# A change to a kernel

A Trainium2 kernel in raw Bass. Each change is traced through the code before it is run; then its result is given, and at the end why.

## The inputs

From the reference program:

~~~python
kernel_name = 'mk_adj_preln_d2_adj_r2_13f6dd'
~~~

The reference program's inputs, by name, type and shape:

~~~text
x: float32 [2048, 512]
adj: float32 [2048, 2048]
L0_gnn_adj_scaling_factor: float32 []
L0_gnn_weight: float32 [512, 512]
L0_gnn_wgt_alpha: float32 []
L0_gnn_act_alpha: float32 []
L0_gnn_act_alpha2: float32 []
~~~

## The kernel

This version passes the check below. Parts that the changes do not touch are left out, as marked.

~~~python
import numpy as np
import concourse.bass as bass
from concourse import mybir
from contextlib import ExitStack
P = 128
N = 2048
D = 512
T = N // P
KD = D // P
W = N // 2
# ... lines 11 to 29 stand in the diff
    ds = bass.ds
    ctx = ExitStack()
    with ctx:
        def sb(name, cols, dt=f32):
            return ctx.enter_context(nc.sbuf_tensor(name, [P, cols], dt))
        def pb(name, cols, dt=f32):
            return ctx.enter_context(nc.psum_tensor(name, [P, cols], dt))
        def sem(name):
            return ctx.enter_context(nc.semaphore(name))
        at = sb("at", T * PAIR, f16)
        feat = sb("feat", T * D)
        featp = feat[:, :].bitcast(f16)
        small = sb("small", T * D, f16)
        a_in = sb("a_in", 4 * W)
        zp = a_in[:, :].bitcast(f16)
# ... lines 45 to 51 stand in the diff
        scal = sb("scal", 4)
# ... lines 53 to 59 stand in the diff
        pause = sb("pause", 1)
        var = sb("var", 2 * T)
        inv = sb("inv", 2 * T)
        nt1 = sb("nt1", 2 * T)
        nt2 = sb("nt2", 2 * T)
        rowsum = sb("rowsum", UNITS)
        mask = sb("mask", T)
        rd = sb("rd", T)
        shift = sb("shift", T)
        cz = sb("cz", T)
        wstat = sb("wstat", 4)
        colp = sb("colp", UNITS * B)
        late_shift = sb("late_shift", T)
        cols = sb("cols", T)
        def late(tile, off, cols, dt):
            v = at[:, tile * PAIR + off:tile * PAIR + off + cols * (2 if dt == f32 else 1)]
            return v.bitcast(f32) if dt == f32 else v
        w_raw = late(14, 0, KD * D, f32)
        w_int = late(13, 0, KD * D, f16)
        hq = [late(13, 2048 + 1024 * k, 2 * D, f16) for k in range(2)]
        xq = [late(12, 2048 * k, 2 * D, f32) for k in range(2)]
        sq = [late(11, 2048 * k, 2 * D, f32) for k in range(2)]
        hT = [late(10, 1024 * k, 2 * D, f16) for k in range(2)]
        ps_a = pb("ps_a", 2 * D)
        ps_b = pb("ps_b", 2 * D)
        ps_p = pb("ps_p", 2 * D)
        ps_h = pb("ps_h", D)
        ps_m = pb("ps_m", D)
# ... lines 88 to 99 stand in the diff
            return ps_p[:, (r % 2) * D:(r % 2 + 1) * D]
        scal_in = sem("scal_in")
# ... lines 102 to 114 stand in the diff
        wst_ps = sem("wst_ps")
        w_scaled = sem("w_scaled")
        w_ready = sem("w_ready")
# ... lines 118 to 131 stand in the diff
        athi = sem("athi")
        atlo = sem("atlo")
        prod_done = sem("prod_done")
# ... lines 135 to 137 left out
        late_ready = sem("late_ready")
# ... lines 139 to 141 left out
        slo = sem("slo")
# ... lines 143 to 149 left out
        x_tiles = x.rearrange("(t p) d -> p t d", p=P)
        out_tiles = out.rearrange("(t p) d -> p t d", p=P)
# ... lines 152 to 169 stand in the diff
            return split[:, (2 * k + lo) * W:(2 * k + lo + 1) * W]
        def at_half(r, lo, h):
            return at[:, r * PAIR + lo * N + h * W:r * PAIR + lo * N + (h + 1) * W]
        def at_block(r, lo, j):
            return at[:, ds(r * PAIR + lo * N + j * P, P)]
        def at_across(h, lo, j):
            return at4[:, B * h:B * (h + 1), lo, j * P:(j + 1) * P]
        def g_part(t, lo):
            return featp[:, ds(t * 2 * D + lo * D, D)]
        def z_part(j, lo):
            if j < B:
# ... lines 181 to 195 stand in the diff
                  .then_inc(arr_sem(u), 16)
            def rows_again(u):
                sp.wait_ge(turned, before(u) + 1)
                sp.wait_ge(rs_done, before(u) + 1)
                rows(u)
            def store_x1(t):
                sp.wait_ge(x1_ready, t + 1)
# ... lines 203 to 227 stand in the diff
            for k in range(4):
                for t in range(4 * k, 4 * k + 4):
                    sp.wait_ge(x1_stored[t], 16)
                sp.dma_start(feat3[:, 4 * k:4 * k + 4, :], out_tiles[:, 4 * k:4 * k + 4, :]).then_inc(x1_back[k], 16)
            for t in range(T):
                sp.wait_ge(y_out, t + 1)
                sp.dma_start(out_tiles[:, t:t + 1, :], feat3[:, t:t + 1, :]).then_inc(out_stored, 16)
            sp.wait_ge(out_stored, 16 * T)
        @block.gpsimd
        def _(pool):
            nc.gpsimd.memset(mean_of[:, :], 1.0 / P).then_inc(consts, 1)
            nc.gpsimd.memset(ident32[:, :], 0.0).then_inc(consts, 1)
            pool.wait_ge(consts, 2)
            nc.gpsimd.affine_select(out=ident32[:, :], in_=ident32[:, :], compare_op=ALU.not_equal, fill=1.0,
# ... lines 242 to 274 stand in the diff
                  .then_inc(athi, 1)
            def normalise(n):
                if 2 * n in GROUPS:
                    act.wait_ge(shift_ready, GROUPS.index(2 * n) + 1)
                if n >= 2:
                    act.wait_ge(hq_ready, n - 1)
                for t in (2 * n, 2 * n + 1):
                    last = nc.scalar.activation(xq[n % 2][:, (t % 2) * D:(t % 2 + 1) * D], feat[:, t * D:(t + 1) * D],
                                                ACT.Relu, bias=shift[:, t:t + 1], scale=rd[:, t:t + 1])
                last.then_inc(xn_ready, 1)
# ... lines 285 to 350 stand in the diff
                act.wait_ge(x1_stored[t], 16)
                act.wait_ge(gt_ready, t + 1)
# ... lines 353 to 360 stand in the diff
                    act.wait_ge(half_used, used(v - 2))
                nc.scalar.activation(part(v % 2, 0), sum_in(v), ACT.Copy).then_inc(shi, 1)
# ... lines 363 to 389 stand in the diff
                z_hi(t)
        @block.vector
        def _(dve):
            count = [0]
            def link(ins, fill=None):
                ins.then_inc(chain, 1)
                count[0] += 1
# ... lines 397 to 412 stand in the diff
                if t % 2 == 0:
                    dve.wait_ge(x_in[t // 2], 16)
                return nc.vector.bn_stats(stats(t), feat[:, t * D:(t + 1) * D])
            def aggr(n, fill=None):
                for t in (2 * n, 2 * n + 1):
                    last = nc.vector.bn_aggr(mv[:, 2 * t:2 * t + 2], stats(t))
# ... lines 419 to 457 stand in the diff
                                               at_half(u // 2, 0, u % 2), ALU.mult, ALU.subtract).then_inc(atlo, 1)
            for k in range(KD):
                if k % 2 == 0:
                    dve.wait_ge(w_in[k // 2], 16)
                last = nc.vector.bn_stats(st[:, 6 * k:6 * k + 6], w_raw[:, k * D:(k + 1) * D])
            link(last)
            nc.vector.bn_aggr(wstat[:, 0:2], st[:, 0:6 * KD]).then_inc(wst_ready, 1)
            bn(0)
            dve.wait_ge(wst_ready, 1)
            dve.wait_ge(wst_ps, 1)
            link(nc.vector.tensor_tensor(wstat[:, 2:3], wstat[:, 0:1], ps_m[:, 0:1], ALU.subtract))
            nc.vector.scalar_tensor_tensor(wstat[:, 3:4], wstat[:, 2:3], wstat[:, 2:3], wstat[:, 1:2],
# ... lines 470 to 532 stand in the diff
                nc.vector.scalar_tensor_tensor(xr, l0_bank(r), c_out, xr, ALU.mult, ALU.add).then_inc(x1_ready, 1)
# ... lines 534 to 554 stand in the diff
                link(nc.vector.scalar_tensor_tensor(rd[:, a:b], inv[:, T + a:T + b], SG, inv[:, a:b],
# ... lines 556 to 579 stand in the diff
                                        ALU.subtract).then_inc(g_ready, 1)
            def sum_unit(v):
# ... lines 582 to 588 stand in the diff
                    link(last)
                    diag = u[:, (j % B) * P:(j % B + 1) * P]
                    last = nc.vector.scalar_tensor_tensor(diag, ident[:, :], 2 * SA, diag, ALU.mult, ALU.add)
                last.then_inc(sum_ready, 1)
            def sum_lo(v):
                dve.wait_ge(shi, v + 1)
                nc.vector.tensor_tensor(part(v % 2, 1), sum_in(v), part(v % 2, 0), ALU.subtract).then_inc(slo, 1)
            def z_lo(t):
# ... lines 597 to 630 stand in the diff
                    sum_unit(v + 1)
                sum_lo(v)
            for t in range(B, T):
                z_lo(t)
            for t in range(T):
# ... lines 636 to 638 left out
                nc.vector.scalar_tensor_tensor(xr, BANK[t % 2], 1.0 / (SA * SZ), xr, ALU.mult, ALU.add)\
                  .then_inc(y_out, 1)
        @block.tensor
        def _(pe):
            pe.wait_ge(consts, 4)
            for n, col in enumerate((0, 3)):
                pe.wait_ge(wst_ready, n + 1)
                nc.tensor.matmul(ps_m[:, n:n + 1], mean_of[:, :], wstat[:, col:col + 1], start=True, stop=True)\
# ... lines 647 to 673 stand in the diff
                last.then_inc(hT_ps, 1)
            def turn(u):
# ... lines 676 to 683 stand in the diff
                last.then_inc(turned, 1)
            def layer0(r, js):
                if js[0] == 0:
                    if 2 <= r < 14:
                        pe.wait_ge(x1_ready, r - 1)
                    pe.wait_ge(atlo, 2 * r + 2)
                for j in js:
                    if r == 0 and j % 2 == 0:
                        pe.wait_ge(sq_ready, j // 2 + 1)
                    for lo in range(2):
                        last = nc.tensor.matmul(l0_bank(r), at_block(r, lo, j), small[:, j * D:(j + 1) * D],
# ... lines 695 to 752 stand in the diff
                                pe.wait_ge(atlo, UNITS)
                            if t >= 4:
# ... lines 755 to 757 left out
                    for lo, g_lo in ((0, 0), (0, 1), (1, 0)):
                        last = nc.tensor.matmul(BANK[t], part(k, lo)[:, t * P:(t + 1) * P], g_part(j, g_lo),
                                                start=(first and lo + g_lo == 0), stop=False)
                last.then_inc(half_used, 1)
            def second_last(h, k, j, v):
                pe.wait_ge(slo, v + 1)
                if h == 0:
                    pe.wait_ge(g_ready, j + 1)
                for t in range(B):
# ... lines 767 to 769 left out
                    last.then_inc(z_ps, 1)
# ... lines 771 to 781 left out
            def third(c, n, first):
                t = 2 * c + n
                if first:
                    pe.wait_ge(z_ready, B + n + 1)
# ... lines 786 to 793 left out
                last.then_inc(y_done, 1)
# ... lines 795 to 816 left out
~~~

## The check

Each version is built for the chip and then run in the instruction-level simulator with its race detector on. The run must end, and the outputs must be finite and agree with the reference within bounds. A version can fail by a data race, a semaphore race, a deadlock, NaN or inf, wrong values, a read of memory that it has not written, or a refusal by the build. The simulator fills memory that was never written with NaN and refuses most reads of bytes that still belong to an earlier tile.

## Change 1, to the kernel above

~~~diff
--- before.py
+++ after.py
@@ -11,19 +11,18 @@
 B = W // P
 UNITS = 2 * T
 PAIR = 2 * N
-RING = 6
-EARLY = 6
-AHEAD = 14
+RING = 4
+AHEAD = 12
 ACT_LEVELS = 2 ** 4 - 1
 WGT_LEVELS = 2 ** 3 - 1
 SA = 256.0
 SG = 256.0
 SZ = 32.0
-GROUPS = (0, 2, 6, 10, T)
-LATE_GROUPS = (0, 13, 15, T)
+GROUPS = (0, 2, 4, 8, 12, T)
+LATE_GROUPS = (0, 13, T)
+LATE_SUMS = (2, 3)
 MAGIC = 1.5 * 2.0 ** 23
 EPS = 1e-5
-ACT_COPIES = 4
 def gnn_kernel(nc, x, adj, adj_scale, weight, wgt_alpha, act_alpha, act_alpha2, out):
     f32, f16 = mybir.dt.float32, mybir.dt.float16
     ALU, ACT, AXIS = mybir.AluOpType, mybir.ActivationFunctionType, mybir.AxisListType
@@ -45,7 +44,6 @@
         split = sb("split", 2 * 2 * W, f16)
         splitf = split[:, :].bitcast(f32)
         tmp = sb("tmp", 2 * D)
-        junk = tmp[:, 0:D].bitcast(f16)
         ident = sb("ident", P, f16)
         ident32 = sb("ident32", P)
         mean_of = sb("mean_of", P)
@@ -53,7 +51,7 @@
         rec = sb("rec", 4)
         cst = sb("cst", 8)
         c_act, c_sup, c_out, c_wgt = cst[:, 0:1], cst[:, 1:2], cst[:, 2:3], cst[:, 3:4]
-        pos_magic, b_wgt = cst[:, 4:5], cst[:, 5:6]
+        b_wgt = cst[:, 4:5]
         st = sb("st", 8 * 6)
         mv = sb("mv", T * 2)
         mv3 = mv[:, :].rearrange("p (t two) -> p t two", two=2)
@@ -88,12 +86,12 @@
         BANK = [ps_a[:, 0:D], ps_a[:, D:2 * D], ps_b[:, 0:D], ps_b[:, D:2 * D], ps_h[:, :], ps_m[:, :],
                 ps_p[:, 0:D], ps_p[:, D:2 * D]]
         def turn_bank(u):
-            return ps_a if u < EARLY or u % 2 == 0 else ps_b
+            return ps_p if u < 2 else ps_b if u % 2 == 0 else ps_a
         def turn_before(u):
-            return u if u <= EARLY else u - 1
+            return 0 if u in (0, 2) else u - 1 if u > 3 else 1 if u == 1 else 0
         hT_ps_bank = [ps_h[:, :].bitcast(f16), ps_m[:, :].bitcast(f16)]
-        def sup_bank(t):
-            return ps_b[:, (t % 2) * D:(t % 2 + 1) * D]
+        def sup_banks(m):
+            return ps_b if m % 2 == 0 else ps_a
         def l0_bank(r):
             if r >= 14:
                 return (ps_h, ps_m)[r - 14][:, :]
@@ -102,13 +100,13 @@
         w_in = [sem("w_in0"), sem("w_in1")]
         x_in = [sem(f"x_in{n}") for n in range(T // 2)]
         a_arr = [sem(f"a_arr{k}") for k in range(AHEAD)]
+        s_pre = [sem(f"s_pre{k}") for k in range(2)]
         s_arr = [sem(f"s_arr{k}") for k in range(4)]
         x1_stored = [sem(f"x1_stored{t}") for t in range(T)]
         x1_back = [sem(f"x1_back{k}") for k in range(4)]
         out_stored = sem("out_stored")
         consts = sem("consts")
         chain = sem("chain")
-        magic_set = sem("magic_set")
         var_ready = sem("var_ready")
         sd_ready = sem("sd_ready")
         wst_ready = sem("wst_ready")
@@ -118,14 +116,12 @@
         c_wgt_ready = sem("c_wgt_ready")
         shift_ready = sem("shift_ready")
         xn_ready = sem("xn_ready")
-        xq_ready = sem("xq_ready")
         hq_ready = sem("hq_ready")
         hT_ps = sem("hT_ps")
         hT_ready = sem("hT_ready")
-        hT_moved = sem("hT_moved")
         sup_ps = sem("sup_ps")
         sup_out = sem("sup_out")
-        sup_clamped = sem("sup_clamped")
+        sup_rounded = sem("sup_rounded")
         sq_ready = sem("sq_ready")
         turned = sem("turned")
         rs_done = sem("rs_done")
@@ -152,18 +148,22 @@
         feat3 = feat[:, :].rearrange("p (t d) -> p t d", d=D)
         at4 = at[:, :].rearrange("p (r two i) -> p r two i", two=2, i=N)
         def unit_in(u):
-            if EARLY <= u < AHEAD:
-                tile = (15, 9, 8, 7)[(u - EARLY) // 2]
-                return late(tile, u % 2 * 2 * W, W, f32)
-            k = u % RING if u < EARLY else (u - AHEAD) % RING
-            return a_in[:, k * W:(k + 1) * W] if k < 4 else splitf[:, (k - 4) * W:(k - 3) * W]
+            if RING <= u < AHEAD:
+                return late((9, 8, 7, 15)[(u - RING) // 2], u % 2 * 2 * W, W, f32)
+            return a_in[:, (u % RING) * W:(u % RING + 1) * W]
         def before(u):
             return u - AHEAD if u < AHEAD + RING else u - RING
-        SLOT = (2, 3, 0, 1)
-        LAST_USER = [max(u for u in range(AHEAD, UNITS) if (u - AHEAD) % RING == k) for k in SLOT]
         def sum_in(v):
-            k = SLOT[v % 4]
+            if v == 0:
+                return splitf[:, W:2 * W]
+            if v == 1:
+                return tmp[:, :]
+            k = (v - 2) % 4
             return a_in[:, k * W:(k + 1) * W]
+        def sum_arrival(v):
+            return s_pre[v] if v < 2 else s_arr[(v - 2) % 4]
+        def sum_arrivals(v):
+            return 16 if v < 2 else 16 * ((v - 2) // 4 + 1)
         def used(v):
             return v - v // T + 1
         def part(k, lo):
@@ -181,15 +181,14 @@
                 return small[:, (2 * j + lo) * D:(2 * j + lo + 1) * D]
             return zp[:, (2 * (j - B) + lo) * D:(2 * (j - B) + lo + 1) * D]
         def arr_sem(u):
-            return a_arr[u] if u < AHEAD else a_arr[(u - AHEAD) % RING]
+            return a_arr[u] if u < AHEAD else a_arr[u % RING]
+        TURNS = {r: [2 * r + 4, 2 * r + 5] for r in range(4, T - 2)}
+        TURNS.update({1: [4, 5, 6], 2: [7, 8], 3: [9, 10, 11]})
         def arrivals(u):
             return 16 if u < AHEAD else 16 * ((u - AHEAD) // RING + 2)
         @block.sync
         def _(sp):
-            for h in range(2):
-                sp.dma_start(w_raw[:, 2 * h * D:2 * (h + 1) * D].rearrange("p (k d) -> p k d", d=D),
-                             weight.rearrange("(k p) d -> p k d", p=P)[:, 2 * h:2 * h + 2, :]).then_inc(w_in[h], 16)
-            for n in range(T // 2):
+            def load_x(n):
                 sp.dma_start(feat3[:, 2 * n:2 * n + 2, :], x_tiles[:, 2 * n:2 * n + 2, :]).then_inc(x_in[n], 16)
             def rows(u):
                 sp.dma_start(unit_in(u), adj[(u // 2) * P:(u // 2 + 1) * P, (u % 2) * W:(u % 2 + 1) * W])\
@@ -203,25 +202,34 @@
                 sp.dma_start(out_tiles[:, t:t + 1, :], feat3[:, t:t + 1, :]).then_inc(x1_stored[t], 16)
             def sums(v):
                 h, j = v // T, v % T
-                sp.dma_start(sum_in(v), adj[j * P:(j + 1) * P, h * W:(h + 1) * W]).then_inc(s_arr[v % 4], 16)
-            def first_sums(v, last_user):
-                sp.wait_ge(turned, last_user + 1)
-                sp.wait_ge(rs_done, last_user + 1)
-                sums(v)
-            for u in range(AHEAD):
+                sp.dma_start(sum_in(v), adj[j * P:(j + 1) * P, h * W:(h + 1) * W]).then_inc(sum_arrival(v), 16)
+            for h in range(2):
+                sp.dma_start(w_raw[:, 2 * h * D:2 * (h + 1) * D].rearrange("p (k d) -> p k d", d=D),
+                             weight.rearrange("(k p) d -> p k d", p=P)[:, 2 * h:2 * h + 2, :]).then_inc(w_in[h], 16)
+            for n in range(4):
+                load_x(n)
+            rows(0)
+            rows(1)
+            for n in range(4, T // 2):
+                load_x(n)
+            for u in range(2, AHEAD):
                 rows(u)
+            sums(0)
+            sums(1)
             for u in range(AHEAD, UNITS):
                 rows_again(u)
-                if u % 2 and u >= 17:
-                    store_x1((u - 17) // 2)
-            for t in range(8, 12):
-                store_x1(t)
-            for v in range(4):
-                first_sums(v, LAST_USER[v])
+                if u % 2 and u >= 13:
+                    store_x1((u - 13) // 2)
+            store_x1(10)
+            for v in range(2, 6):
+                sp.wait_ge(turned, UNITS - 6 + v + 1)
+                sp.wait_ge(rs_done, UNITS - 6 + v + 1)
+                sums(v)
+            store_x1(11)
             store_x1(12)
-            for v in range(4, UNITS):
-                if v in (4, 5, 6):
-                    store_x1(v + 9)
+            for v in range(6, UNITS):
+                if v in (6, 7, 8):
+                    store_x1(v + 7)
                 sp.wait_ge(slo, v - 3)
                 sums(v)
             sp.wait_ge(z_ps, 2 * B)
@@ -242,33 +250,21 @@
                                     base=0, pattern=[[-1, P]], channel_multiplier=1).then_inc(consts, 1)
             pool.wait_ge(consts, 3)
             nc.gpsimd.tensor_copy(ident[:, :], ident32[:, :]).then_inc(consts, 1)
-            def rows_out(n):
-                pool.wait_ge(xq_ready, n + 1)
-                if n >= 2:
-                    pool.wait_ge(hT_ps, n - 1)
-                nc.gpsimd.tensor_scalar(hq[n % 2], xq[n % 2], -MAGIC, 1.0, ALU.add, ALU.mult).then_inc(hq_ready, 1)
-            def support_out(m):
-                pool.wait_ge(sup_clamped, m + 1)
-                nc.gpsimd.tensor_scalar(small[:, 2 * m * D:2 * (m + 1) * D], sq[m % 2], -MAGIC, 1.0,
-                                        ALU.add, ALU.mult).then_inc(sq_ready, 1)
-            for n in range(T // 2):
-                rows_out(n)
-                if n >= 3:
-                    support_out(n - 3)
-            for m in range(T // 2 - 3, T // 2):
-                support_out(m)
         @block.scalar
         def _(act):
-            for n, v in enumerate((adj_scale, wgt_alpha, act_alpha, act_alpha2)):
+            for n, v in ((2, act_alpha), (1, wgt_alpha), (3, act_alpha2), (0, adj_scale)):
                 act.dma_start(scal[:, n:n + 1], v.partition_broadcast(P)).then_inc(scal_in, 16)
             def root(n, a, b):
                 act.wait_ge(var_ready, n)
                 nc.scalar.activation(nt1[:, a:b], var[:, a:b], ACT.Sqrt).then_inc(sd_ready, 1)
+            def group_root(g):
+                root(g + 1, GROUPS[g] + (g > 0), GROUPS[g + 1] + 1)
+            def late_sqrt(g):
+                root(6 + g, 0 if g == 0 else T + LATE_GROUPS[g], T + LATE_GROUPS[g + 1])
             def row_sum(u):
                 act.wait_ge(arr_sem(u), arrivals(u))
-                if u:
-                    act.wait_ge(rs_done, u)
-                nc.scalar.activation(junk, unit_in(u), ACT.Copy, accum_out=rowsum[:, u:u + 1]).then_inc(rs_done, 1)
+                act.wait_ge(turned, u + 1)
+                nc.scalar.activation(unit_in(u), unit_in(u), ACT.Copy, accum_out=rowsum[:, u:u + 1]).then_inc(rs_done, 1)
             def hi_turned(u):
                 act.wait_ge(turned, u + 1)
                 nc.scalar.activation(at_half(u // 2, 0, u % 2), turn_bank(u)[:, :], ACT.Copy, scale=SA)\
@@ -285,66 +281,23 @@
             def copy_transposes(m):
                 act.wait_ge(hT_ps, m + 1)
                 if m >= 2:
-                    act.wait_ge(sup_ps, 2 * (m - 1))
-                nc.scalar.activation(hT[m % 2], hT_ps_bank[m % 2], ACT.Copy).then_inc(hT_ready, 1)
+                    act.wait_ge(sup_ps, m - 1)
+                nc.scalar.activation(hT[m % 2], hT_ps_bank[m % 2], ACT.Relu, scale=-1.0).then_inc(hT_ready, 1)
             def scale_support(m):
-                for t in (2 * m, 2 * m + 1):
-                    act.wait_ge(sup_ps, t + 1)
-                    if m >= 2:
-                        act.wait_ge(sq_ready, m - 1)
-                    nc.scalar.activation(sq[m % 2][:, (t % 2) * D:(t % 2 + 1) * D], sup_bank(t), ACT.Identity,
-                                         bias=pos_magic, scale=c_sup).then_inc(sup_out, 1)
-            def group_root(g):
-                root(g + 1, GROUPS[g] + (g > 0), GROUPS[g + 1] + 1)
-            act.wait_ge(magic_set, 1)
-            group_root(0)
-            normalise(0)
-            act.wait_ge(c_wgt_ready, 1)
-            for h in range(2):
+                act.wait_ge(sup_ps, m + 1)
+                if m >= 2:
+                    act.wait_ge(sup_rounded, m - 1)
+                nc.scalar.activation(sq[m % 2], sup_banks(m)[:, :], ACT.Relu, scale=c_sup).then_inc(sup_out, 1)
+            def scale_weights(h):
+                act.wait_ge(c_wgt_ready, 1)
                 half = w_raw[:, 2 * h * D:2 * (h + 1) * D]
                 nc.scalar.activation(half, half, ACT.Identity, bias=b_wgt, scale=c_wgt).then_inc(w_scaled, 1)
-                if h == 0:
-                    group_root(1)
-            copy_transposes(0)
-            normalise(1)
-            normalise(2)
-            group_root(2)
-            copy_transposes(1)
-            scale_support(0)
-            normalise(3)
-            hi_turned(0)
-            copy_transposes(2)
-            scale_support(1)
-            normalise(4)
-            group_root(3)
-            hi_turned(1)
-            copy_transposes(3)
-            scale_support(2)
-            normalise(5)
-            hi_turned(2)
-            scale_support(3)
-            normalise(6)
-            hi_turned(3)
-            scale_support(4)
-            normalise(7)
-            hi_turned(4)
-            scale_support(5)
-            hi_turned(5)
-            scale_support(6)
-            scale_support(7)
-            for u in range(EARLY, UNITS):
-                if u < 2 * EARLY:
-                    row_sum(2 * (u - EARLY))
-                    row_sum(2 * (u - EARLY) + 1)
-                else:
-                    row_sum(u)
-                hi_turned(u)
-            def late_root(g):
-                root(5 + g, 0 if g == 0 else T + LATE_GROUPS[g], T + LATE_GROUPS[g + 1])
             def g_tile(t):
-                act.wait_ge(late_ready, 1 + (t >= LATE_GROUPS[1]) + (t >= LATE_GROUPS[2]))
+                act.wait_ge(late_ready, 1 + (t >= LATE_GROUPS[1]))
                 if t >= 2:
                     act.wait_ge(g_ready, t - 1)
+                else:
+                    act.wait_ge(slo, 2)
                 nc.scalar.activation(tmp[:, (t % 2) * D:(t % 2 + 1) * D], feat[:, t * D:(t + 1) * D], ACT.Relu,
                                      bias=late_shift[:, t:t + 1], scale=rd[:, t:t + 1]).then_inc(gt_ready, 1)
             def g_hi(t):
@@ -353,8 +306,6 @@
                 nc.scalar.activation(g_part(t, 0), tmp[:, (t % 2) * D:(t % 2 + 1) * D], ACT.Copy).then_inc(ghi, 1)
             def sum_hi(v):
                 act.wait_ge(sum_ready, v + 1)
-                if v == 0:
-                    act.wait_ge(turned, UNITS)
                 if v >= 2 and (v - 2) % T == T - 1:
                     act.wait_ge(z_ps, B * ((v - 2) // T + 1))
                 elif v >= 2:
@@ -363,27 +314,60 @@
             def z_hi(t):
                 act.wait_ge(z_ps, t + 1)
                 nc.scalar.activation(z_part(t, 0), BANK[t % B], ACT.Copy, scale=cz[:, t:t + 1]).then_inc(zhi, 1)
-            late_root(0)
+            group_root(0)
+            normalise(0)
+            scale_weights(0)
+            group_root(1)
+            scale_weights(1)
+            normalise(1)
+            copy_transposes(0)
+            group_root(2)
+            copy_transposes(1)
+            normalise(2)
+            scale_support(0)
+            hi_turned(0)
+            normalise(3)
+            copy_transposes(2)
+            group_root(3)
+            scale_support(1)
+            hi_turned(1)
+            copy_transposes(3)
+            for n in range(4, T // 2):
+                if n == 5:
+                    group_root(4)
+                normalise(n)
+                scale_support(n - 2)
+                copy_transposes(n)
+            scale_support(T // 2 - 2)
+            scale_support(T // 2 - 1)
+            hi_turned(2)
+            hi_turned(3)
+            for u in range(4, UNITS):
+                hi_turned(u)
+                if u < 8:
+                    row_sum(2 * u - 8)
+                    row_sum(2 * u - 7)
+                else:
+                    row_sum(u)
+                if u == 22:
+                    sum_hi(0)
+                if u == 26:
+                    sum_hi(1)
+            late_sqrt(0)
             g_tile(0)
-            sum_hi(0)
             g_hi(0)
             g_tile(1)
-            sum_hi(1)
             g_hi(1)
-            late_root(1)
-            g_tile(2)
-            g_hi(2)
-            late_root(2)
+            late_sqrt(1)
             for v in range(2, T):
-                if v + 1 < T:
-                    g_tile(v + 1)
+                g_tile(v)
                 sum_hi(v)
-                if v + 1 < T:
-                    g_hi(v + 1)
+                g_hi(v)
             sum_hi(T)
+            for t in range(B - 1):
+                z_hi(t)
             sum_hi(T + 1)
-            for t in range(B):
-                z_hi(t)
+            z_hi(B - 1)
             for v in range(T + 2, UNITS):
                 sum_hi(v)
             for t in range(B, T):
@@ -397,16 +381,13 @@
                 if fill:
                     fill()
                 dve.wait_ge(chain, count[0])
-            def newton(n, a, b, fill=()):
-                fill = list(fill) + [None] * (5 - len(fill))
-                s = (lambda t: t[:, a:b])
+            def rsqrt(n, s, fill=()):
+                fill = list(fill) + [None] * (4 - len(fill))
                 dve.wait_ge(sd_ready, n)
                 link(nc.vector.reciprocal(s(inv), s(nt1)), fill[0])
                 link(nc.vector.tensor_tensor(s(nt2), s(inv), s(inv), ALU.mult), fill[1])
                 link(nc.vector.tensor_tensor(s(nt2), s(nt2), s(var), ALU.mult), fill[2])
                 link(nc.vector.tensor_scalar(s(nt2), s(nt2), -0.5, 1.5, ALU.mult, ALU.add), fill[3])
-                link(nc.vector.tensor_tensor(s(inv), s(inv), s(nt2), ALU.mult), fill[4])
-            nc.vector.memset(pos_magic, MAGIC).then_inc(magic_set, 1)
             def stats(t):
                 return st[:, 24 + 6 * (t % 4):30 + 6 * (t % 4)]
             def bn(t):
@@ -419,39 +400,46 @@
                 link(last, fill)
             def group_var(a, b):
                 nc.vector.tensor_scalar(var[:, a + 1:b + 1], mv3[:, a:b, 1], EPS, None, ALU.add).then_inc(var_ready, 1)
-            def group_scale(n, a, b, fill=()):
+            def group_scale(n, fill=()):
+                a, b = GROUPS[n], GROUPS[n + 1]
                 skip = 1 if a else 0
-                newton(n, a + skip, b + 1, fill[:5])
-                link(nc.vector.tensor_scalar(rd[:, a:b], inv[:, a + 1:b + 1], c_act, None, ALU.mult),
-                     fill[5] if len(fill) > 5 else None)
-                nc.vector.scalar_tensor_tensor(shift[:, a:b], mv3[:, a:b, 0], -1.0, rd[:, a:b],
-                                               ALU.mult, ALU.mult).then_inc(shift_ready, 1)
+                fill = list(fill) + [None] * (6 - len(fill))
+                rsqrt(n + 1, lambda t: t[:, a + skip:b + 1], fill[:4])
+                link(nc.vector.scalar_tensor_tensor(rd[:, a:b], inv[:, a + 1:b + 1], c_act, nt2[:, a + 1:b + 1],
+                                                    ALU.mult, ALU.mult), fill[4])
+                link(nc.vector.scalar_tensor_tensor(shift[:, a:b], mv3[:, a:b, 0], -1.0, rd[:, a:b],
+                                                    ALU.mult, ALU.mult), fill[5])
+                nc.vector.tensor_scalar(shift[:, a:b], shift[:, a:b], float(ACT_LEVELS), None, ALU.add)\
+                  .then_inc(shift_ready, 1)
             def quantise(n):
                 dve.wait_ge(xn_ready, n + 1)
-                nc.vector.tensor_scalar(xq[n % 2], xq[n % 2], float(ACT_LEVELS), MAGIC, ALU.min, ALU.add)\
-                  .then_inc(xq_ready, 1)
-            def copy_transposes(m):
-                dve.wait_ge(hT_ps, m + 1)
-                dve.wait_ge(sup_ps, 2 * (m - 1))
-                nc.vector.tensor_copy(hT[m % 2], hT_ps_bank[m % 2]).then_inc(hT_moved, 1)
+                if n >= 2:
+                    dve.wait_ge(hT_ps, n - 1)
+                nc.vector.tensor_scalar(hq[n % 2], xq[n % 2], -(MAGIC + ACT_LEVELS), MAGIC, ALU.add, ALU.add)\
+                  .then_inc(hq_ready, 1)
+            def round_support(m):
+                dve.wait_ge(sup_out, m + 1)
+                nc.vector.tensor_scalar(small[:, 2 * m * D:2 * (m + 1) * D], sq[m % 2], MAGIC, -MAGIC,
+                                        ALU.add, ALU.add).then_inc(sup_rounded, 1)
             def clip_support(m):
-                dve.wait_ge(sup_out, 2 * m + 2)
-                nc.vector.tensor_scalar(sq[m % 2], sq[m % 2], MAGIC, MAGIC + ACT_LEVELS, ALU.max, ALU.min)\
-                  .then_inc(sup_clamped, 1)
+                dve.wait_ge(sup_rounded, m + 1)
+                both = small[:, 2 * m * D:2 * (m + 1) * D]
+                nc.vector.tensor_scalar(both, both, float(ACT_LEVELS), None, ALU.min).then_inc(sq_ready, 1)
             def round_weights(h):
-                half = w_raw[:, 2 * h * D:2 * (h + 1) * D]
                 dve.wait_ge(w_scaled, h + 1)
-                return nc.vector.tensor_scalar(half, half, MAGIC, MAGIC + WGT_LEVELS, ALU.add, ALU.min)
+                return nc.vector.tensor_scalar(w_int[:, 2 * h * D:2 * (h + 1) * D], w_raw[:, 2 * h * D:2 * (h + 1) * D],
+                                               MAGIC, -MAGIC, ALU.add, ALU.add)
             def weights_out(h):
-                nc.vector.tensor_scalar(w_int[:, 2 * h * D:2 * (h + 1) * D], w_raw[:, 2 * h * D:2 * (h + 1) * D],
-                                        MAGIC - WGT_LEVELS, -MAGIC, ALU.max, ALU.add).then_inc(w_ready, 1)
+                half = w_int[:, 2 * h * D:2 * (h + 1) * D]
+                nc.vector.tensor_scalar(half, half, float(WGT_LEVELS), float(-WGT_LEVELS), ALU.min, ALU.max)\
+                  .then_inc(w_ready, 1)
             def column_sum(u):
                 dve.wait_ge(athi, u + 1)
                 nc.vector.tensor_reduce(colp[:, u * B:(u + 1) * B],
                                         turn_bank(u)[:, :].rearrange("p (b i) -> p b i", i=P), AXIS.X, ALU.add)
             def column_sum_late(u):
                 both = at4[:, u // 2, :, (u % 2) * W:(u % 2 + 1) * W].rearrange("p two (b i) -> p b two i", i=P)
-                nc.vector.tensor_reduce(colp[:, u * B:(u + 1) * B], both, AXIS.XY, ALU.add)
+                return nc.vector.tensor_reduce(colp[:, u * B:(u + 1) * B], both, AXIS.XY, ALU.add)
             def lo_turned(u):
                 dve.wait_ge(athi, u + 1)
                 nc.vector.scalar_tensor_tensor(at_half(u // 2, 1, u % 2), turn_bank(u)[:, :], SA,
@@ -470,63 +458,72 @@
                                            ALU.mult, ALU.add).then_inc(wst_ready, 1)
             link(bn(1))
             aggr(0)
+            dve.wait_ge(scal_in, 64)
+            nc.vector.reciprocal(rec[:, :], scal[:, :])
             dve.wait_ge(wst_ps, 2)
             nc.vector.tensor_scalar(var[:, 0:1], ps_m[:, 1:2], float(D * D) / float(D * D - 1), None, ALU.mult)
             group_var(GROUPS[0], GROUPS[1])
-            dve.wait_ge(scal_in, 64)
-            link(nc.vector.reciprocal(rec[:, :], scal[:, :]), lambda: bn(2))
             def scales():
-                nc.vector.tensor_scalar(c_act, rec[:, 2:3], float(ACT_LEVELS), None, ALU.mult)
+                nc.vector.tensor_scalar(c_act, rec[:, 2:3], -float(ACT_LEVELS), None, ALU.mult)
                 nc.vector.tensor_scalar(c_sup, scal[:, 2:3], scal[:, 1:2], 1.0 / WGT_LEVELS, ALU.mult, ALU.mult)
+            def more_scales():
                 nc.vector.tensor_scalar(c_out, rec[:, 0:1], scal[:, 0:1], scal[:, 3:4], ALU.mult, ALU.mult)
-            def more_scales():
+            def weights_scale():
+                link(nc.vector.tensor_tensor(inv[:, 0:1], inv[:, 0:1], nt2[:, 0:1], ALU.mult))
+                link(nc.vector.tensor_scalar(c_wgt, inv[:, 0:1], rec[:, 1:2], float(WGT_LEVELS), ALU.mult, ALU.mult))
+                nc.vector.tensor_scalar(b_wgt, ps_m[:, 0:1], c_wgt, -1.0, ALU.mult, ALU.mult).then_inc(c_wgt_ready, 1)
+            def last_scales():
                 nc.vector.tensor_scalar(c_sup, c_sup, rec[:, 3:4], None, ALU.mult)
                 nc.vector.tensor_scalar(c_out, c_out, 1.0 / (ACT_LEVELS * SA), None, ALU.mult)
-            def weights_scale():
-                nc.vector.tensor_scalar(c_wgt, inv[:, 0:1], rec[:, 1:2], float(WGT_LEVELS), ALU.mult, ALU.mult)
-            group_scale(1, GROUPS[0], GROUPS[1], [scales, None, more_scales, None, None, weights_scale])
+            group_scale(0, [scales, more_scales])
+            weights_scale()
+            last_scales()
+            bn(2)
             link(bn(3))
-            nc.vector.tensor_scalar(b_wgt, ps_m[:, 0:1], c_wgt, -1.0, ALU.mult, ALU.mult).then_inc(c_wgt_ready, 1)
-            aggr(1, lambda: bn(4))
-            link(bn(5))
+            aggr(1)
+            group_var(GROUPS[1], GROUPS[2])
+            bn(4)
+            quantise(0)
+            group_scale(1)
+            link(round_weights(0), lambda: bn(5))
+            weights_out(0)
             aggr(2)
-            group_var(GROUPS[1], GROUPS[2])
-            quantise(0)
-            group_scale(2, GROUPS[1], GROUPS[2], [lambda: round_weights(0), lambda: round_weights(1)])
-            weights_out(0)
+            link(round_weights(1), lambda: bn(6))
             weights_out(1)
-            bn(6)
             link(bn(7))
+            aggr(3)
+            group_var(GROUPS[2], GROUPS[3])
             quantise(1)
-            aggr(3, lambda: bn(8))
-            link(bn(9))
-            aggr(4)
-            group_var(GROUPS[2], GROUPS[3])
+            group_scale(2, [lambda: bn(8), None, lambda: bn(9)])
+            aggr(4, lambda: bn(10))
+            link(bn(11))
+            aggr(5)
+            group_var(GROUPS[3], GROUPS[4])
             quantise(2)
-            group_scale(3, GROUPS[2], GROUPS[3], [lambda: bn(10), None, lambda: bn(11)])
-            clip_support(0)
-            aggr(5, lambda: bn(12))
-            link(bn(13))
+            round_support(0)
+            lo_turned(0)
+            group_scale(3, [lambda: clip_support(0), None, lambda: bn(12)])
             quantise(3)
-            aggr(6, lambda: bn(14))
+            bn(13)
+            round_support(1)
+            aggr(6, lambda: clip_support(1))
+            lo_turned(1)
+            bn(14)
             link(bn(15))
             aggr(7)
-            group_var(GROUPS[3], GROUPS[4])
-            lo_turned(0)
-            clip_support(1)
+            group_var(GROUPS[4], GROUPS[5])
             quantise(4)
-            group_scale(4, GROUPS[3], GROUPS[4])
-            lo_turned(1)
-            for n in range(ACT_COPIES + 1, T // 2):
-                clip_support(n - 3)
+            round_support(2)
+            group_scale(4, [lambda: clip_support(2)])
+            for n in range(5, T // 2):
                 quantise(n)
-                copy_transposes(n - 1)
-                lo_turned(n - 3)
-            copy_transposes(T // 2 - 1)
-            clip_support(5)
-            lo_turned(5)
-            clip_support(6)
-            clip_support(7)
+                round_support(n - 2)
+                clip_support(n - 2)
+            for m in range(T // 2 - 2, T // 2):
+                round_support(m)
+                clip_support(m)
+            lo_turned(2)
+            lo_turned(3)
             def x1_tile(r):
                 dve.wait_ge(prod_done, r + 1)
                 xr = feat[:, r * D:(r + 1) * D]
@@ -534,21 +531,18 @@
                 dve.wait_ge(x1_ready, r + 1)
                 link(nc.vector.bn_stats(stats(r), xr))
                 nc.vector.bn_aggr(mv[:, 2 * r:2 * r + 2], stats(r))
-            for r in range(12):
-                column_sum(2 * r + EARLY)
-                lo_turned(2 * r + EARLY)
-                x1_tile(r)
-                if r < EARLY:
-                    column_sum_late(r)
-                column_sum(2 * r + EARLY + 1)
-                lo_turned(2 * r + EARLY + 1)
+            def turned_out(u):
+                column_sum(u)
+                lo_turned(u)
             def late_var(g):
                 a, b = LATE_GROUPS[g], LATE_GROUPS[g + 1]
                 link(nc.vector.memset(pause[:, :], 0.0))
                 nc.vector.tensor_scalar(var[:, T + a:T + b], mv3[:, a:b, 1], EPS, None, ALU.add).then_inc(var_ready, 1)
             def late_scale(g):
                 a, b = LATE_GROUPS[g], LATE_GROUPS[g + 1]
-                newton(5 + g, 0 if g == 0 else T + a, T + b)
+                first = 0 if g == 0 else T + a
+                rsqrt(6 + g, lambda t: t[:, first:T + b])
+                link(nc.vector.tensor_tensor(inv[:, first:T + b], inv[:, first:T + b], nt2[:, first:T + b], ALU.mult))
                 if g == 0:
                     link(nc.vector.tensor_tensor(inv[:, 0:T], inv[:, 0:T], mask[:, :], ALU.mult))
                     nc.vector.tensor_scalar(cz[:, :], inv[:, 0:T], 0.5 * SZ / (SA * SG), None, ALU.mult)
@@ -556,24 +550,6 @@
                                                     ALU.mult, ALU.mult))
                 nc.vector.scalar_tensor_tensor(late_shift[:, a:b], mv3[:, a:b, 0], -1.0, rd[:, a:b],
                                                ALU.mult, ALU.mult).then_inc(late_ready, 1)
-            link(nc.vector.memset(pause[:, :], 0.0))
-            link(nc.vector.tensor_scalar(colp[:, 0:EARLY * B], colp[:, 0:EARLY * B], 1.0 / SA, None, ALU.mult))
-            column_sum(30)
-            lo_turned(30)
-            x1_tile(12)
-            column_sum(31)
-            lo_turned(31)
-            rs3 = rowsum[:, :].rearrange("p (t two) -> p t two", two=2)
-            link(nc.vector.memset(pause[:, :], 0.0))
-            nc.vector.tensor_reduce(cols[:, :], colp[:, :].rearrange("p (r t) -> p t r", t=T), AXIS.X, ALU.add)
-            dve.wait_ge(rs_done, UNITS)
-            link(nc.vector.tensor_tensor(nt2[:, 0:T], rs3[:, :, 0], rs3[:, :, 1], ALU.add))
-            link(nc.vector.tensor_tensor(nt2[:, 0:T], nt2[:, 0:T], cols[:, :], ALU.add))
-            link(nc.vector.tensor_scalar(nt2[:, 0:T], nt2[:, 0:T], 0.5, 1.0, ALU.mult, ALU.add))
-            link(nc.vector.tensor_scalar(mask[:, :], nt2[:, 0:T], 0.0, None, ALU.is_gt))
-            nc.vector.tensor_scalar(var[:, 0:T], nt2[:, 0:T], 1e-30, None, ALU.max)
-            late_var(0)
-            late_scale(0)
             def g_low(t):
                 dve.wait_ge(ghi, t + 1)
                 nc.vector.tensor_tensor(g_part(t, 1), tmp[:, (t % 2) * D:(t % 2 + 1) * D], g_part(t, 0),
@@ -582,7 +558,7 @@
                 h, j = v // T, v % T
                 u = sum_in(v)
                 u3 = u.rearrange("p (t i) -> p t i", i=P)
-                dve.wait_ge(s_arr[v % 4], 16 * (v // 4 + 1))
+                dve.wait_ge(sum_arrival(v), sum_arrivals(v))
                 link(nc.vector.scalar_tensor_tensor(u3, u3, SA, at_across(h, 0, j), ALU.mult, ALU.add))
                 last = nc.vector.tensor_tensor(u3, u3, at_across(h, 1, j), ALU.add)
                 if j // B == h:
@@ -597,34 +573,58 @@
                 dve.wait_ge(zhi, t + 1)
                 nc.vector.scalar_tensor_tensor(z_part(t, 1), BANK[t % B], cz[:, t:t + 1], z_part(t, 0),
                                                ALU.mult, ALU.subtract).then_inc(z_ready, 1)
-            sum_unit(0)
+            for r in range(1, 14):
+                now = TURNS[r]
+                turned_out(now[0])
+                x1_tile(r - 1)
+                for u in now[1:]:
+                    turned_out(u)
+                if r in LATE_SUMS:
+                    column_sum_late(r)
+                if r == 8:
+                    sum_unit(0)
+                if r == 9:
+                    sum_lo(0)
+                if r == 10:
+                    sum_unit(1)
+                if r == 11:
+                    sum_lo(1)
+            a, b = LATE_SUMS[0] * B, (LATE_SUMS[-1] + 1) * B
+            link(nc.vector.memset(pause[:, :], 0.0))
+            link(nc.vector.tensor_scalar(colp[:, a:b], colp[:, a:b], 1.0 / SA, None, ALU.mult))
+            nc.vector.tensor_reduce(cols[:, :], colp[:, :].rearrange("p (r t) -> p t r", t=T), AXIS.X, ALU.add)
+            rs3 = rowsum[:, :].rearrange("p (t two) -> p t two", two=2)
+            dve.wait_ge(rs_done, UNITS)
+            link(nc.vector.tensor_tensor(nt2[:, 0:T], rs3[:, :, 0], rs3[:, :, 1], ALU.add))
+            link(nc.vector.tensor_tensor(nt2[:, 0:T], nt2[:, 0:T], cols[:, :], ALU.add))
+            link(nc.vector.tensor_scalar(nt2[:, 0:T], nt2[:, 0:T], 0.5, 1.0, ALU.mult, ALU.add))
+            link(nc.vector.tensor_scalar(mask[:, :], nt2[:, 0:T], 0.0, None, ALU.is_gt))
+            nc.vector.tensor_scalar(var[:, 0:T], nt2[:, 0:T], 1e-30, None, ALU.max)
+            late_var(0)
+            late_scale(0)
             x1_tile(13)
-            sum_lo(0)
             g_low(0)
-            sum_unit(1)
+            sum_unit(2)
+            g_low(1)
             x1_tile(14)
+            sum_unit(3)
+            x1_tile(15)
             late_var(1)
-            sum_lo(1)
-            g_low(1)
             late_scale(1)
-            sum_unit(2)
-            x1_tile(15)
-            late_var(2)
+            sum_lo(2)
             g_low(2)
-            late_scale(2)
-            sum_lo(2)
-            g_low(3)
             for v in range(3, T):
-                sum_unit(v)
+                if v + 1 < T:
+                    sum_unit(v + 1)
                 sum_lo(v)
-                if v + 1 < T:
-                    g_low(v + 1)
+                g_low(v)
             sum_unit(T)
             sum_unit(T + 1)
             sum_lo(T)
+            for t in range(B - 1):
+                z_lo(t)
             sum_lo(T + 1)
-            for t in range(B):
-                z_lo(t)
+            z_lo(B - 1)
             sum_unit(T + 2)
             for v in range(T + 2, UNITS):
                 if v + 1 < UNITS:
@@ -647,27 +647,23 @@
                   .then_inc(wst_ps, 1)
             def keep_warm(products):
                 for _ in range(products):
-                    nc.tensor.matmul(ps_p[:, D:D + P], mean_of[:, :], mean_of[:, :], start=True, stop=True)
-            def wait_copied(m):
-                if m < ACT_COPIES:
-                    pe.wait_ge(hT_ready, m + 1)
-                else:
-                    pe.wait_ge(hT_moved, m - ACT_COPIES + 1)
+                    nc.tensor.matmul(ps_a[:, D:D + P], mean_of[:, :], mean_of[:, :], start=True, stop=True)
             def support(m):
-                wait_copied(m)
-                for t in (2 * m, 2 * m + 1):
-                    if t >= 2:
-                        pe.wait_ge(sup_out, t - 1)
+                pe.wait_ge(hT_ready, m + 1)
+                if m >= 2:
+                    pe.wait_ge(sup_out, m - 1)
+                for t in range(2):
                     for k in range(KD):
-                        last = nc.tensor.matmul(sup_bank(t), hT[m % 2][:, ((t % 2) * KD + k) * P:((t % 2) * KD + k + 1) * P],
+                        last = nc.tensor.matmul(sup_banks(m)[:, t * D:(t + 1) * D],
+                                                hT[m % 2][:, (t * KD + k) * P:(t * KD + k + 1) * P],
                                                 w_int[:, k * D:(k + 1) * D], start=(k == 0), stop=(k == KD - 1))
-                    last.then_inc(sup_ps, 1)
+                last.then_inc(sup_ps, 1)
             def transpose_rows(n):
                 pe.wait_ge(hq_ready, n + 1)
                 if n == 1:
                     pe.wait_ge(c_wgt_ready, 1)
                 if n >= 2:
-                    wait_copied(n - 2)
+                    pe.wait_ge(hT_ready, n - 1)
                 for k in range(2 * KD):
                     last = nc.tensor.transpose(hT_ps_bank[n % 2][:, k * P:(k + 1) * P], hq[n % 2][:, k * P:(k + 1) * P],
                                                ident[:, :])
@@ -676,8 +672,8 @@
                 pe.wait_ge(arr_sem(u), arrivals(u))
                 if turn_before(u):
                     pe.wait_ge(atlo, turn_before(u))
-                if u == EARLY + 1:
-                    pe.wait_ge(sup_out, T)
+                if u in (2, 3):
+                    pe.wait_ge(sup_out, T // 2 - 3 + u)
                 for k in range(B):
                     last = nc.tensor.transpose(turn_bank(u)[:, k * P:(k + 1) * P], unit_in(u)[:, k * P:(k + 1) * P],
                                                ident32[:, :])
@@ -695,58 +691,52 @@
                                                 start=(j == 0 and lo == 0), stop=(j == T - 1 and lo == 1))
                 if js[-1] == T - 1:
                     last.then_inc(prod_done, 1)
-            keep_warm(26)
+            keep_warm(14)
             transpose_rows(0)
-            keep_warm(8)
+            keep_warm(4)
+            transpose_rows(1)
             pe.wait_ge(w_ready, 2)
             support(0)
-            transpose_rows(1)
-            keep_warm(3)
-            support(1)
             turn(0)
             transpose_rows(2)
-            keep_warm(3)
-            support(2)
+            support(1)
             turn(1)
             transpose_rows(3)
-            keep_warm(2)
+            support(2)
+            transpose_rows(4)
             support(3)
+            transpose_rows(5)
+            layer0(0, [0, 1])
+            support(4)
+            transpose_rows(6)
+            layer0(0, [2, 3])
+            support(5)
+            transpose_rows(7)
+            layer0(0, [4, 5])
+            support(6)
+            layer0(0, [6, 7])
+            support(7)
+            layer0(0, [8, 9])
             turn(2)
-            transpose_rows(4)
-            support(4)
+            layer0(0, [10, 11])
             turn(3)
-            layer0(0, [0, 1])
-            transpose_rows(5)
-            support(5)
-            turn(4)
-            layer0(0, [2, 3])
-            transpose_rows(6)
-            support(6)
-            turn(5)
-            layer0(0, [4, 5])
-            transpose_rows(7)
-            support(7)
-            layer0(0, [6, 7])
-            layer0(0, [8, 9])
-            layer0(0, [10, 11])
-            layer0(0, [12, 13])
-            layer0(0, [14, 15])
-            turn(EARLY)
-            layer0(1, list(range(B)))
-            turn(EARLY + 1)
-            layer0(1, list(range(B, T)))
-            for r in range(2, 14):
-                turn(2 * r + EARLY - 2)
-                layer0(r, list(range(B)))
-                turn(2 * r + EARLY - 1)
-                layer0(r, list(range(B, T)))
+            layer0(0, [12, 13, 14, 15])
+            for r in range(1, 14):
+                now = TURNS[r]
+                turn(now[0])
+                layer0(r, list(range(0, 4)))
+                turn(now[1])
+                layer0(r, list(range(4, 10)))
+                if len(now) > 2:
+                    turn(now[2])
+                layer0(r, list(range(10, T)))
             layer0(14, list(range(T)))
             layer0(15, list(range(T)))
             def second(h, first, k, j, v):
                 pe.wait_ge(slo, v + 1)
                 if h == 0:
                     pe.wait_ge(g_ready, j + 1)
-                for t in range(B):
+                for t in (0, 1, 2, 3, 6, 7, 4, 5) if first and h == 0 else range(B):
                     if first:
                         if h == 0:
                             if t == 0:
~~~

### Trace

1. Hunks in order.
- Constants: RING 4, AHEAD 12, GROUPS with five groups, LATE_GROUPS with two, LATE_SUMS (2, 3). EARLY, ACT_COPIES and `junk` go.
- `cst` slots: `pos_magic` goes and `b_wgt` moves to 4:5.
- PSUM: `turn_bank`, `turn_before` and `sup_banks`.
- Semaphores: `s_pre` and `sup_rounded` are added; `magic_set`, `xq_ready`, `hT_moved` and `sup_clamped` go.
- Staging: `unit_in`, `sum_in`, `arr_sem`, TURNS.
- Sync queue order is rewritten.
- GpSimd loses its rounding work.
- ACT: `row_sum` in place, ReLU forms, new order.
- DVE: `rsqrt`, new quantise and rounding, new order, column sums moved.
- PE: new order.

2. Staging ring. Units 0-3 are in `a_in`, 4-11 in late tiles 9, 8, 7, 15, and 12 onward in `a_in` slot `u % 4`. Unit 12 has `before` = 0 and waits turned 1 and rs_done 1. Its arrival is `16 * ((12-12)//4+2)` = 32 on a_arr[0], after unit 0's 16. Unit 16 has before 12 and expects 48. Unit 31 has before 27 and expects 16*6 = 96 on a_arr[3], from units 3, 15, 19, 23, 27, 31, which is six arrivals. The counts agree.

3. In-place `row_sum`. It overwrites `unit_in(u)` while PE might be transposing it. `act.wait_ge(turned, u + 1)` closes that, and `rows_again` waits rs_done before reloading. ACT order is hi_turned(4), row sums 0, 1; then 5 with 2, 3; 6 with 4, 5; 7 with 6, 7; then one each. rs_done therefore counts units in order. Tile 7 holds units 8 and 9 and is rewritten by hi_turned(14), well after row_sum(9).

4. PSUM reuse.
- Units 0 and 1 use ps_p. turn(1) waits atlo 1.
- layer0(0) writes ps_p only after `pe.wait_ge(atlo, 2 * r + 2)` = 2, so both readers are done.
- turn(2) takes ps_b, last used by support(6), and waits sup_out 8-3+2 = 7. turn(3) takes ps_a, last used by support(7), and waits 8.
- turn(4) waits atlo 3, covering unit 2's bank. turn(31) waits 30, covering unit 29's.
- support(m) waits sup_out m-1 for its two-bank pair.
- ps_m: transpose_rows(1) waits c_wgt_ready, posted by the last statistics read.
No collision appears.

5. Warm-up deadlock? ACT scale_weights(0) needs c_wgt_ready, given after group_scale(0), which needs only sd_ready 1. group_root(1) needs var_ready 2, given before DVE's group_scale(1). DVE round_support(0) needs sup_out 1: PE support(0) needs w_ready 2 and hT_ready 1, both posted earlier. group_scale(3) needs sd_ready 4, from group_root(3) after copy_transposes(2), which needs hq_ready 3 from quantise(2), issued before it. group_scale(4) needs sd_ready 5, which follows transpose_rows(4) and quantise(4), also earlier. Group counts reach 5, and the late roots use 6 and 7. No cycle is seen.

6. Arithmetic of the new rounding. c_act is negative, so rd = -s and shift = s*mean + 15; ReLU gives max(15 - q, 0). `-(MAGIC + 15)` then `+MAGIC` rounds this to min(q, 15) - 15 in rounded form, and the copy's `Relu, scale=-1.0` gives hT = 15 - that first result.

7. Correcting the last clause of step 6: with z = max(15 - q, 0), quantise gives round(z - 15) = -min(round q, 15), and Relu with scale -1 gives clamp(round q, 0, 15). That is the intended quantiser. The support path is ReLU, round, then min 15, which is equivalent to the old clamp.

8. Early sums. sum_in(0) is `splitf[:, W:2*W]`, the bytes of part(1). sum_hi(1) writes part(1) after sum_ready 2, which DVE posts after sum_lo(0) has read those bytes; the Trainium skill calls the DVE queue strict FIFO. sum_in(1) is `tmp`, 2*D = 1024 = W columns, and g_tile(0) and g_tile(1) wait slo 2. sum_unit(0) at r = 8 needs at tiles 0-7, units 0-15; turned_out has reached unit 21 by then.

9. Column sums: who writes every part of `colp`? The reader is `nc.vector.tensor_reduce(cols[:, :], colp[:, :].rearrange("p (r t) -> p t r", t=T), ...)`. It reads all UNITS*B = 256 columns, unit u owning u*8 to u*8+8.
- `column_sum` is called only by `turned_out`, whose units come from TURNS: r=1 gives 4, 5, 6; r=2 gives 7, 8; r=3 gives 9, 10, 11; r=4 gives 12, 13; r=13 gives 30, 31. That writes columns 32-255.
- `column_sum_late(r)` runs `if r in LATE_SUMS`, so for units 2 and 3, writing columns 16-31. The rescale covers a = 16 to b = 32 only.
- Units 0 and 1 get `lo_turned(0)` and `lo_turned(1)` in the warm-up. `lo_turned` writes only the at low half. No `column_sum(0)` or `column_sum(1)` appears among the fills passed to `group_scale`, `aggr` or `link`, nor elsewhere.
The removed loop had called `column_sum_late(r)` for r = 0 to 5, which included both.

10. Could another name write columns 0-15? `colp` is its own `sb("colp", UNITS * B)` with no bitcast alias in the printed text. The left-out DVE lines (636-638) stand in the final output loop, after the reduce. The omission is unconditional. Every t takes one r = 0 term from these 16 columns: t 0-7 from unit 0 and t 8-15 from unit 1. All of `cols` is therefore spoiled, then nt2, mask and var.

11. Remaining places. The TURNS order matches between PE and DVE, so atlo counts units in order. x1_tile(r-1) precedes store_x1 in use: rows_again(14) follows store_x1(0), and x1_tile(0) needs only layer0(0). The sums 2-5 wait turned and rs_done for units 28-31, in slots 0-3 matching (v-2)%4.

12. Weighing. The synchronisation and bank changes traced close. The certain fault is the reduce over `colp` columns 0-15, which nothing has written. The simulator holds NaN there, so the failure is met at that read. It should be reported as a read of unwritten memory; NaN found on the way is the near alternative label.

Verdict before the run: it reads memory that it has not written, or goes out of bounds (chance of passing: 4 in 100).

### Result

The version failed with a data race.

~~~text
RaceCondition: Single-core race (core 0)
READ(st) without proper synchronization with prior op WRITE(st) which is DVE instruction #45, but this READ is only synchronized with DVE instructions through #44.
Prior Instruction I-852 : DVE BNStats out=[dt.float32@st_set+30:[[48, 128], [1, 6]]] in=[dt.float32@feat_set+2560:[[8192, 128], [1, 512]]] 
Current Instruction I-856 : DVE BNStatsAggregate out=[dt.float32@mv_set+10:[[32, 128], [1, 2]]] in=[dt.float32@st_set+30:[[48, 128], [1, 6]]]  update:S[chain]++1
~~~

## Trying a fix

The message sets a BNStats of `feat` from column 2560, tile 5, against the BNStatsAggregate that writes `mv` columns 10 and 11. Both use `st` from column 30, which is `stats(5)`. The change issues `link(round_weights(0), lambda: bn(5))`. `link` increments `chain` on the rounding, calls the fill, then waits for the rounding alone, so the wait ends at DVE #44 and leaves `bn(5)`, #45, uncovered. `weights_out(0)` adds no wait before `aggr(2)`. A repair can wait on an increment issued at or after `bn(5)`; linking `bn(5)` also covers the earlier rounding for `weights_out(0)`. The same slip stands at `bn(13)`: neither it nor `round_support(1)` is chained before `aggr(6)`. Separately, step 9 holds: `colp` columns 0 to 15 have no writer, so units 0 and 1 need `column_sum`.

~~~diff
--- before.py
+++ after.py
@@ -486,5 +486,6 @@
             quantise(0)
             group_scale(1)
-            link(round_weights(0), lambda: bn(5))
+            round_weights(0)
+            link(bn(5))
             weights_out(0)
             aggr(2)
@@ -502,10 +503,12 @@
             quantise(2)
             round_support(0)
+            column_sum(0)
             lo_turned(0)
             group_scale(3, [lambda: clip_support(0), None, lambda: bn(12)])
             quantise(3)
-            bn(13)
+            link(bn(13))
             round_support(1)
             aggr(6, lambda: clip_support(1))
+            column_sum(1)
             lo_turned(1)
             bn(14)
~~~

Waits on `bn(5)` and `bn(13)` cover everything DVE issued up to them, so both aggregates read finished statistics. Each added wait on `chain` counts an increment of the same queue and cannot form a cycle. The two column sums read the bank before the `atlo` increment that releases it, unscaled as `column_sum` expects, and the rescale from column 16 leaves them alone. The other statistics pairs trace as chained. The risk is a further fault in the large reordering, likely beside left-out lines. Chance of passing: 74 in 100.

The patched version passed the check.

The pass confirms that the four edits together suffice; it proves none of them alone, the `column_sum` calls included, and the patched version was not run on a chip. The patch cures the race with real waits. It gives up the fill behind the wait on `round_weights(0)`: `weights_out(0)` now also waits for `bn(5)`. Issuing `bn(5)` before `link(round_weights(0))` would order the same pair.

## Why change 1 failed

The deciding rule, from the message and the Trainium skill's page on VectorE, is that a same-engine read after write with no explicit drain between needs a semaphore. Before change 1, `link(bn(5))` stood directly ahead of `aggr(2)`, and `link(bn(13))` came before `aggr(6, ...)`. A second rule, on which this run did not report, is that a reduce needs a writer for every column it reads; the removed `column_sum_late(r)` for r below `EARLY` had covered units 0 and 1.

On a chip `weights_out(0)` and the first `bn_aggr` stand between the pair. The page measured that one intervening DVE op removes staleness, though not for these instructions, so likely only the checker objects.

The trace in hindsight. No step visited the `bn`/`aggr` pairs. Step 5 walked the same DVE block for deadlock, and step 12's "The synchronisation and bank changes traced close" rested mainly on cross-engine waits. Step 8 used the strict FIFO order of the DVE queue for an ACT write after a DVE read, where waiting for the increment of a later DVE instruction is enough; queue order with no wait does not make a same-engine read after write safe. Listing, for each `aggr(n)`, the last link issued at or after both `bn` calls would have exposed `bn(5)` and `bn(13)`.

The finding of steps 9 and 10 is sound: `colp` columns 0 to 15 have no writer before the reduce. The patched version supplies them with `column_sum(0)` and `column_sum(1)`. Step 12 ranked it first wrongly, because that reduce comes long after the warm-up race; its own failure was not run. Step 7 rightly corrects step 6.

To carry over. When a change reorders Vector work that is hidden behind a chain wait, check for each consumer that an increment issued at or after its producer has been waited for; an instruction issued as a fill after the increment is not covered by that wait.
